# A change to a kernel

A Trainium2 kernel in raw Bass. Each change is traced through the code before it is run; then its result is given, and at the end why.

## The inputs

From the reference program:

~~~python
kernel_name = 'mk_cond_seq_d1_seqx_r2_d9c5c8'
~~~

The reference program's inputs, by name, type and shape:

~~~text
x: float32 [2, 2048, 512]
cond_1024: float32 [2, 512]
L0_cond_Wc: float32 [512, 3072]
L0_cond_bc: float32 [3072]
L0_cond_Wq: float32 [512, 512]
L0_cond_bq: float32 [512]
L0_cond_Wk: float32 [512, 512]
L0_cond_bk: float32 [512]
L0_cond_Wv: float32 [512, 512]
L0_cond_bv: float32 [512]
L0_cond_Wo: float32 [512, 512]
L0_cond_bo: float32 [512]
L0_cond_W1: float32 [512, 2048]
L0_cond_b1: float32 [2048]
L0_cond_W2: float32 [2048, 512]
L0_cond_b2: float32 [512]
~~~

## The kernel

This version passes the check below. Parts that the changes do not touch are left out, as marked.

~~~python
import concourse.bass as bass
from concourse import mybir
from contextlib import ExitStack
F32 = mybir.dt.float32
F32R = mybir.dt.float32r
ALU = mybir.AluOpType
ACT = mybir.ActivationFunctionType
AX = mybir.AxisListType
P = 128
B, S, H = 2, 2048, 512
NH = 16
DH = H // NH
# ... lines 13 to 15 left out
HPG = P // DH
G = NH // HPG
TOK = 512
TT = TOK // P
NBLK = B * S // TOK
BPB = S // TOK
NKT = S // P
# ... lines 23 to 32 left out
class Shared:
    def __init__(self, nc, ctx):
        def sb(name, shape):
            return ctx.enter_context(nc.sbuf_tensor(name, shape, F32))
        self.ident = sb("ident", [P, P])
        self.ones = sb("ones", [P, P])
# ... lines 39 to 46 left out
        self.inv_rows = nc.dram_tensor("inv_rows", [HPG, TOK], F32, kind="Internal").ap()
# ... lines 48 to 52 left out
def load_stacked(sp, dst, src, parts, group, tok, done):
    for r, part in enumerate(parts):
        sp.dma_start(dst[r * DH:(r + 1) * DH, :, :].bitcast(F32),
                     src[bass.ds(group, 1), :, part, tok:tok + TOK].rearrange("a (h c) n -> c (a h) n", c=DH)).then_inc(done, 16)
def project(nc, sh, x, c, Wc, bc, Wq, bq, Wk, bk, Wv, bv, b1, bo, b2):
    with ExitStack() as ctx:
        def sb(name, shape, dt=F32):
            return ctx.enter_context(nc.sbuf_tensor(name, shape, dt))
        def pb(name, shape):
            return ctx.enter_context(nc.psum_tensor(name, shape, F32))
        def sem(name):
            return ctx.enter_context(nc.semaphore(name))
# ... lines 65 to 167 left out
        def _(pool):
# ... lines 169 to 172 left out
            pool.memset(sh.ones[:, :], 1.0).then_inc(const_ready, 1)
# ... lines 174 to 188 left out
        def _(v):
            steps = [0]
            def after(ins):
                steps[0] += 1
                ins.then_inc(dve, 1)
                v.wait_ge(dve, steps[0])
            def norm(k, i, q):
# ... lines 196 to 205 left out
                v.tensor_scalar(var_eps[:, :], mv[:, :, 1], EPS, None, ALU.add).then_inc(stats_ready, 1)
# ... lines 207 to 228 left out
            after(v.tensor_copy(sh.vecs[:, :], c_bank[:, 0:ROWS]))
            v.tensor_scalar(sh.bq_scaled[:, :], sh.vecs[:, ROW_BQ:ROW_BQ + KT], 1.0 / DH, None, ALU.mult).then_inc(vecs_ready, 1)
            v.wait_ge(const_ready, 5)
            after(v.tensor_reduce(select[:, :], sh.ident[:, :].rearrange("p (s r) -> p r s", s=KT)[:, 0:B, :], AX.X, ALU.add))
            for b in range(B):
                last = v.tensor_scalar(select_wide[:, b, :], sh.ones[:, :], select[:, b:b + 1], None, ALU.mult)
            last.then_inc(select_ready, 1)
            norm(0, 0, 0)
            def mod_columns(e, column, one):
                v.wait_ge(g_done, RESULTS[e] + 1)
                part = PARTS[e]
                for b in range(B):
                    last = v.tensor_tensor(sh.mod[:, b, column:column + KT], g_bank[:, :].rearrange("p (t b) -> p b t", t=H // 2)[:, b, 0:KT],
                                           sh.vecs[:, ROW_BC + part * KT:ROW_BC + (part + 1) * KT], ALU.add)
                if one:
                    after(last)
                    last = v.tensor_scalar(sh.mod[:, :, column:column + KT], sh.mod[:, :, column:column + KT], 1.0, None, ALU.add)
                last.then_inc(g_taken, 1)
            def gate(e, b):
# ... lines 248 to 250 left out
                after(v.tensor_tensor(sh.gates[:, b, gate, :], g_bank[:, :], bc_wide[:, wide, :], ALU.add))
                v.tensor_tensor(sh.gates[:, b, bias, :], sh.gates[:, b, gate, :], bc_wide[:, 2 + wide, :], ALU.mult).then_inc(g_taken, 1)
            def result(e, b):
                if e == 2:
                    mod_columns(e, SHIFT_MLP, False)
                elif e == 3:
# ... lines 257 to 266 left out
            for n in (1, 2):
                after(high_w(n))
                v.tensor_tensor(w_lo[:, n, :, :], w_raw[n], w_hi[:, n, :, :].bitcast(F32), ALU.subtract).then_inc(w_split[n], 1)
            def body(k, i, q, has_next):
                if has_next:
                    norm(k + 1, i + q, 1 - q)
                split_qk(k, range(N_QK // 2))
                if has_next:
                    split_xm(k + 1, 1 - q)
                split_qk(k, range(N_QK // 2, N_QK))
# ... lines 277 to 286 left out
        def _(act):
# ... lines 288 to 302 left out
            def take_qk(k, ms):
                for m in ms:
# ... lines 305 to 307 left out
                    if m % 2 == 0:
                        ins = act.activation(qk[:, 0, :], mm_bank[m % 4][:, :], ACT.Identity,
                                             scale=1.0 / DH, bias=sh.bq_scaled[:, g:g + 1])
                    else:
                        ins = act.activation(qk[:, 1, :], mm_bank[m % 4][:, :], ACT.Identity,
                                             bias=sh.vecs[:, ROW_BK + g:ROW_BK + g + 1])
                    ins.then_inc(mm_taken, 1)
            def body(k, next_b, has_next):
                if not has_next:
                    for m in range(N_QK // 2):
                        take_qk(k, (m,))
                        for at, e in ROWS_AT:
                            if at == m:
                                take_rows(e)
                else:
                    take_qk(k, range(N_QK // 2))
                if has_next:
                    modulate(k + 1, next_b)
                take_qk(k, range(N_QK // 2, N_QK))
                for t in range(TT):
                    act.wait_ge(mm_done, 1 + PER_BLOCK * k + N_QK + t + 1)
                    act.wait_ge(v_stored[t % 2], 16 * (k * TT // 2 + t // 2) + 1)
                    act.activation(v_out[:, t % 2, :], mm_bank[(N_QK + t) % 4][:, :], ACT.Copy).then_inc(mm_taken, 1)
# ... lines 331 to 361 left out
                pe.matmul(g_bank[:, :], select_wide[:, b, :], c_part[:, e % 2, :], start=True, stop=True).then_inc(g_done, 1)
            def transposes(k, q):
                pe.wait_ge(xn_ready, k + 1)
                for t in range(KT):
                    pe.wait_ge(t_taken, KT * k + t + 1)
                    for s in range(TT):
                        last = pe.transpose(t_bank[t % 2][:, s * P:(s + 1) * P], xb[:, q, s, t * P:(t + 1) * P], sh.ident[:, :])
                    last.then_inc(t_done, 1)
            def three(bank, hi_l, lo_l, hi_r, lo_r):
                for t in range(KT):
                    pe.matmul(bank, hi_l(t), hi_r(t), start=(t == 0), stop=False)
                    pe.matmul(bank, hi_l(t), lo_r(t), start=False, stop=False)
                    last = pe.matmul(bank, lo_l(t), hi_r(t), start=False, stop=(t == KT - 1))
                last.then_inc(mm_done, 1)
            def products(k, q, ms):
                for m in ms:
                    pe.wait_ge(mm_taken, PER_BLOCK * k + m + 1)
                    pe.wait_ge(w_split[m % 2 if m < N_QK else 2], 1)
                    bank = mm_bank[m % 4][:, :]
                    if m < N_QK:
                        n, g = m % 2, m // 2
                        three(bank, lambda t: w_hi[:, n, t, g * P:(g + 1) * P], lambda t: w_lo[:, n, t, g * P:(g + 1) * P],
                              lambda t: xm_hi[:, q, t, :], lambda t: xm_lo[:, q, t, :])
                    else:
                        s = m - N_QK
                        three(bank, lambda t: xm_hi[:, q, t, s * P:(s + 1) * P], lambda t: xm_lo[:, q, t, s * P:(s + 1) * P],
                              lambda t: w_hi[:, 2, t, :], lambda t: w_lo[:, 2, t, :])
            def body(k, q, has_next):
                pe.wait_ge(xm_split, 2 + KT * (k + 1))
                products(k, q, range(N_QK // 2))
                if has_next:
                    transposes(k + 1, 1 - q)
                products(k, q, range(N_QK // 2, PER_BLOCK))
            pe.wait_ge(silu_ready, 1)
            part_rows(0)
            pe.wait_ge(select_ready, 1)
            part_columns(0)
            part_rows(1)
            part_columns(1)
            transposes(0, 0)
            for i in range(0, NBLK // 2 - 1):
                for q in range(2):
                    body(2 * i + q, q, True)
            body(NBLK - 2, 0, True)
            pe.wait_ge(xm_split, 2 + KT * NBLK)
            for m in range(PER_BLOCK):
                products(NBLK - 1, 1, (m,))
                for at, e in ROWS_AT:
                    if at == m:
                        part_rows(e)
                for at, e, b in RESULT_AT:
                    if at == m:
                        part_columns(e) if e < 4 else part_wide(e, b)
STACK = 3 * DH
Q_PARTS, K_PARTS = (0, 0, 1), (0, 1, 0)
N_IT = B * G * BPB
# ... lines 418 to 423 stand in the diff
            return ctx.enter_context(nc.sbuf_tensor(name, shape, dt))
        def pb(name, shape):
            return ctx.enter_context(nc.psum_tensor(name, shape, F32))
        def sem(name):
            return ctx.enter_context(nc.semaphore(name))
        km_space, qm_space = [*sh.space[1:3], *late.space[0:2]], [sh.space[0], late.space[2]]
        km = [t.parts for t in km_space]
        ks = sb("ks", [STACK + 1, HPG, S], F32R)
# ... lines 432 to 439 stand in the diff
        y_raw = sb("y_raw", [P, 2, TOK])
        d_raw, inv = sb("d_raw", [P, TOK]), sb("inv", [P, TOK])
        d_small, inv_small = sb("d_small", [P, HPG * TOK // P]), sb("inv_small", [P, HPG * TOK // P])
        y_out = sb("y_out", [P, 2, TOK])
        s_bank = [pb(f"s_bank{n}", [P, TOK]) for n in range(3)]
        y_bank = pb("y_bank", [P, TOK])
        d_bank = pb("d_bank", [P, TOK])
        m_bank = [pb(f"m_bank{n}", [P, TOK]) for n in range(3)]
        km_in = [sem(f"km_in{c}") for c in range(BPB)]
        ks_in = [sem(f"ks_in{c}") for c in range(BPB)]
        v_in = [sem(f"v_in{c}") for c in range(BPB)]
        qm_in = [sem(f"qm_in{u}") for u in range(2)]
# ... lines 452 to 459 stand in the diff
        m_done, m_taken, neg_ready = sem("m_done"), sem("m_taken"), sem("neg_ready")
        wo_in, next_in = sem("wo_in"), sem("next_in")
        LEAD = 12
        N_QUAD, N_SC = N_PAIR // 2, HPG * NKT
        M_USES = N_MAX + 1
        BEFORE = 3
        def place(i, n):
            return n + (1 if n >= BEFORE or (isinstance(i, int) and i == 0) else 0)
        def place_transposed(i):
            return 0 if isinstance(i, int) and i == N_IT - 1 else BEFORE
        def max_done(i, n):
            return M_USES * i + place(i, n)
        def transposed_done(i):
            return M_USES * (i + 1) + place_transposed(i)
        TAKEN = 3
        def before(at):
            return 2 if at < 2 else 3
        block = ctx.enter_context(nc.Block())
        @block.sync
        def _(sp):
            def load_km(group, c):
                load_stacked(sp, km[c], sh.k_parts, K_PARTS, group, c * TOK, km_in[c])
            def load_ks(group, c):
                load_stacked(sp, ks[:, :, c * TOK:(c + 1) * TOK], sh.k_parts, K_PARTS, group, c * TOK, ks_in[c])
            def load_v(group, c):
                row, col = sp.snap(group // G * S + c * TOK), sp.snap(group % G * P)
                sp.dma_start(vs[:, c * CHUNK:(c + 1) * CHUNK, :],
                             sh.v_rows[bass.ds(row, TOK), bass.ds(col, P)].rearrange("(t p) n -> p t n", p=P)).then_inc(v_in[c], 16)
            def load_qm(group, qt):
                u = qt % 2
                load_stacked(sp, qm[u], sh.q_parts, Q_PARTS, group, qt * TOK, qm_in[u])
            def load_qs(group, qt):
                u = qt % 2
                load_stacked(sp, qs[u], sh.q_parts, Q_PARTS, group, qt * TOK, qs_in[u])
            def load_row(u):
                sp.dma_start(qs[u][STACK:STACK + 1, :, :].rearrange("a h n -> a (h n)").bitcast(F32),
                             neg_max_row[:, :].bitcast(F32)).then_inc(row_in[u], 16)
            def iteration(group, qt, last_group):
                i = BPB * group + qt
                following = [(group + (qt + d) // BPB, (qt + d) % BPB) for d in (1, 2)]
                there = [not (last_group and qt + d >= BPB) for d in (1, 2)]
                if there[1]:
                    sp.wait_ge(m_done, max_done(i, N_MAX - 1))
                    load_qm(*following[1])
                if there[0]:
                    sp.wait_ge(s_done, 1 + N_SC * i)
                    load_qs(*following[0])
                for c in range(BPB - 1 if qt == BPB - 1 else BPB):
                    if qt == BPB - 2 and not last_group:
                        sp.wait_ge(m_done, max_done(i + 1, HPG * TT * (c + 1) - 1))
                        load_km(group + 1, c)
                    if qt == BPB - 1 and not last_group:
                        sp.wait_ge(s_done, 1 + N_SC * i + HPG * CHUNK * (c + 1))
                        load_ks(group + 1, c)
                        sp.wait_ge(av_done, 4 + NKT * i + CHUNK * (c + 1))
                        load_v(group + 1, c)
                if there[0]:
                    sp.wait_ge(m_taken, TAKEN + transposed_done(i + 1))
                    load_row((qt + 1) % 2)
                if qt == BPB - 1 and not last_group:
                    c = BPB - 1
                    sp.wait_ge(s_done, 1 + N_SC * (i + 1))
                    load_ks(group + 1, c)
                    sp.wait_ge(av_done, 4 + NKT * (i + 1))
                    load_v(group + 1, c)
            for c in (2, 3):
                load_km(0, c)
            load_qm(0, 1)
            load_qs(0, 0)
            for c in range(BPB):
                load_ks(0, c)
                load_v(0, c)
            sp.dma_start(late.wo[:, :, :], Wo.rearrange("(t p) n -> p t n", p=P)).then_inc(wo_in, 16)
            sp.wait_ge(m_taken, TAKEN + transposed_done(0))
            load_row(0)
            for group in range(0, B * G - 1):
                for qt in range(BPB):
                    iteration(group, qt, False)
            for qt in range(BPB - 1):
                iteration(B * G - 1, qt, True)
            sp.wait_ge(m_done, max_done(N_IT - 1, N_MAX - 1))
            for c in range(BPB):
                cols = slice(c * MLP // 4, (c + 1) * MLP // 4)
                sp.dma_start(km_space[c].plain[:, :, :], W1[:, cols].rearrange("(t p) n -> p t n", p=P)).then_inc(next_in, 16)
            sp.wait_ge(y_stored[0], 1 + 16 * ((G - 1) * BPB // 2 + 1))
            sp.dma_start(qm_space[0].plain[:, :, :], sh.y_cols[0:G, :, 0:TOK].rearrange("g p n -> p g n")).then_inc(next_in, 16)
            sp.dma_start(qm_space[1].plain[:, :, :], x[0, 0:TOK, :].rearrange("(t p) d -> p t d", p=P)).then_inc(next_in, 16)
            iteration(B * G - 1, BPB - 1, True)
            sp.wait_ge(next_in, 16 * (BPB + 2))
            sp.wait_ge(wo_in, 16)
            for u in range(2):
# ... lines 551 to 580 stand in the diff
                act.wait_ge(av_done, 4 + NKT * (i + 1))
                act.wait_ge(y_normed, i + 1)
                act.activation(y_raw[:, u, :], y_bank[:, :], ACT.Copy).then_inc(y_taken, 1)
            def take_sums(i):
                act.wait_ge(d_done, 2 + N_QUAD * (i + 1))
                act.wait_ge(d_moved, 16 * i + 1)
                act.activation(d_raw[:, :], d_bank[:, :], ACT.Copy).then_inc(d_taken, 1)
            def move_sums(i):
                act.wait_ge(d_taken, 1 + i + 1)
                act.dma_start(d_small[:, :], d_raw[0:P:DH, :]).then_inc(d_moved, 16)
            def store_inv(i):
                act.wait_ge(small_ready, i + 1)
                act.wait_ge(inv_in, 16 * i + 1)
                act.dma_start(sh.inv_rows, inv_small[:, :]).then_inc(inv_stored, 16)
            def load_inv(i):
                act.wait_ge(inv_stored, 16 * (i + 1) + 1)
                act.wait_ge(y_normed, 2 + i)
                act.dma_start(inv[:, :], sh.inv_rows.rearrange("h (a n) -> h a n", a=1).broadcast_to([HPG, DH, TOK])).then_inc(inv_in, 16)
            def store_y(i, u):
                group, tok = act.snap(i // BPB), act.snap(i % BPB * TOK)
# ... lines 601 to 617 stand in the diff
                    if t == 5 and has_prev:
                        move_sums(i - 1)
                    if t == 8 and has_prev:
                        store_inv(i - 1)
                    if t == 10 and has_prev:
                        load_inv(i - 1)
                    if t == 14 and has_prev:
                        store_y(i - 1, 1 - u)
            body(0, 0, False)
            for j in range(0, N_IT // 2 - 2):
# ... lines 628 to 634 stand in the diff
        @block.vector
        def _(v):
            def maximum(i, u, n):
                c, hs = n // (HPG * TT), n % (HPG * TT)
                v.wait_ge(m_done, max_done(i, n))
                v.tensor_reduce(part_max[:, u, hs, c:c + 1], m_bank[place(i, n) % 3][:, :], AX.X, ALU.max).then_inc(m_taken, 1)
            def negative(i, u):
                v.wait_ge(m_taken, TAKEN + max_done(i, N_MAX - 1))
                v.tensor_reduce(neg_max[:, :], part_max[:, u, :, :], AX.X, ALU.max, negate=True).then_inc(neg_ready, 1)
            def as_row(i, row_before=None):
                v.wait_ge(m_done, transposed_done(i))
# ... lines 646 to 656 stand in the diff
                v.wait_ge(inv_stored, 16 * i + 1)
                v.reciprocal(inv_small[:, :], d_small[:, :]).then_inc(small_ready, 1)
            def invert_last(n):
                if n == 0:
                    v.wait_ge(d_taken, 1 + N_IT)
                s = slice(n * QUARTER, (n + 1) * QUARTER)
                v.reciprocal(inv[:, s], d_raw[:, s]).then_inc(inv_ready, 1)
            def normalise(i, u, inv_there):
                v.wait_ge(y_taken, 1 + i + 1)
                v.wait_ge(y_stored[u], 16 * (i // 2) + 1)
# ... lines 667 to 693 stand in the diff
            for n in range(BEFORE):
                maximum(1, 1, n)
            as_row(0)
            for n in range(BEFORE, LEAD):
                maximum(1, 1, n)
            body(0, 0, False, 2)
            for j in range(0, N_IT // 2 - 2):
                body(2 * j + 1, 1, True, 2)
# ... lines 702 to 725 stand in the diff
        @block.tensor
        def _(pe):
            def max_product(i, u, n):
                c, h, s = n // (HPG * TT), n // TT % HPG, n % TT
                if n == 0:
                    pe.wait_ge(qm_in[u], 16 * 3 * (i // 2 + 1))
                if n % (HPG * TT) == 0:
                    pe.wait_ge(km_in[c], 16 * 3 * (i // BPB + 1))
                pe.wait_ge(m_taken, TAKEN + max_done(i, n) - before(place(i, n)))
                pe.matmul(m_bank[place(i, n) % 3][:, :], qm[u][0:STACK, h, s * P:(s + 1) * P], km[c][0:STACK, h, :],
                          start=True, stop=True).then_inc(m_done, 1)
            def max_transpose(i):
                pe.wait_ge(neg_ready, i + 1)
                pe.wait_ge(m_taken, TAKEN + transposed_done(i) - before(place_transposed(i)))
                pe.transpose(m_bank[place_transposed(i) % 3][0:HPG * TT, 0:P], neg_max[:, :], sh.ident[:, :]).then_inc(m_done, 1)
            def scores(i, u, t, h):
                if h == 0 and t % CHUNK == 0:
                    pe.wait_ge(ks_in[t // CHUNK], 16 * 3 * (i // BPB + 1))
# ... lines 744 to 800 stand in the diff
                max_product(1, 1, n)
            max_transpose(0)
# ... lines 803 to 817 stand in the diff
            return ctx.enter_context(nc.sbuf_tensor(name, shape, dt))
        def pb(name, shape):
            return ctx.enter_context(nc.psum_tensor(name, shape, F32))
        def sem(name):
            return ctx.enter_context(nc.semaphore(name))
        w1_raw = [t.plain for t in (*sh.space[1:3], *late.space[0:2])]
        w2_raw = sb("w2_raw", [P, MT, H])
        w1_hi, w1_lo = sb("w1_hi", [P, 2, KT, P], F32R), sb("w1_lo", [P, 2, KT, P], F32R)
        w2_hi, w2_lo = sb("w2_hi", [P, 2, H], F32R), sb("w2_lo", [P, 2, H], F32R)
        wo_hi, wo_lo = sb("wo_hi", [P, KT, H], F32R), sb("wo_lo", [P, KT, H], F32R)
        yb = sh.space[0].plain
        y_hi, y_lo = sb("y_hi", [P, KT, TOK], F32R), sb("y_lo", [P, KT, TOK], F32R)
        xb = [late.space[2].plain, sb("xb2", [P, TT, H])]
        stats, mv = sb("stats2", [P, TT, 6]), sb("mv2", [P, TT, 2])
        var_eps, rstd, neg_half = sb("var_eps2", [P, TT]), sb("rstd2", [P, TT]), sb("neg_half2", [P, TT])
        xn = late.wo
        xm = sb("xm2", [P, KT, TOK])
        xm_hi, xm_lo = sb("xm2_hi", [P, KT, TOK], F32R), sb("xm2_lo", [P, KT, TOK], F32R)
        h = sb("h", [P, 2, TOK])
        h_hi, h_lo = sb("h_hi", [P, 2, TOK], F32R), sb("h_lo", [P, 2, TOK], F32R)
        gated = sb("gated", [P, TT, H])
        acc_bank = [pb(f"acc_bank{t}", [P, H]) for t in range(TT)]
        up_bank = [pb(f"up_bank{n}", [P, TOK]) for n in range(2)]
        o_bank = pb("o_bank", [P, H])
        t_bank = pb("t_bank", [P, TOK])
        w2_in = [sem(f"w2_in{c}") for c in range(4)]
        y_in = [sem(f"y_in{g}") for g in range(G)]
        first_o, first_t = acc_bank, [up_bank[0], t_bank, o_bank, up_bank[1]]
        x_in = [sem(f"x2_in{q}") for q in range(2)]
        stored = [sem(f"stored{q}") for q in range(2)]
        wo_hi_ready, wo_split, half_ready = sem("wo_hi_ready"), sem("wo_split"), sem("half_ready")
        y_biased, y_split, y_hi_step = sem("y_biased"), sem("y_split"), sem("y_hi_step")
        x_biased, wo_done, wo_taken, gated_step, x1_step = sem("x_biased"), sem("wo_done"), sem("wo_taken"), sem("gated_step"), sem("x1_step")
        norm_step, stats_seen, stats_ready, rstd_ready, xn_ready, x1_biased = (
            sem("norm_step2"), sem("stats_seen2"), sem("stats_ready2"), sem("rstd_ready2"), sem("xn_ready2"), sem("x1_biased"))
        t_done, t_taken, xm_hi_step, xm_split = sem("t_done2"), sem("t_taken2"), sem("xm_hi_step"), sem("xm_split2")
        up_done, up_taken, h_hi_step, h_split, down_done = sem("up_done"), sem("up_taken"), sem("h_hi_step"), sem("h_split"), sem("down_done")
        w1_hi_ready, w1_split, w2_hi_ready, w2_split = sem("w1_hi_ready"), sem("w1_split"), sem("w2_hi_ready"), sem("w2_split")
        acc_taken, acc_step, out_ready = sem("acc_taken"), sem("acc_step"), sem("out_ready")
        x_blocks = x.rearrange("b (n t p) d -> (b n) p t d", t=TT, p=P)
        out_blocks = out.rearrange("b (n t p) d -> (b n) t p d", t=TT, p=P)
        block = ctx.enter_context(nc.Block())
        def gate(b, which):
            return sh.gates[:, bass.ds(b, 1), which, :].rearrange("p a n -> p (a n)")
        @block.sync
        def _(sp):
            def load_y(k):
                group, tok = sp.snap(k // BPB * G), sp.snap(k % BPB * TOK)
                for g in range(G):
                    sp.dma_start(yb[:, g, :], sh.y_cols[bass.ds(group + g, 1), :, bass.ds(tok, TOK)].rearrange("a p n -> p (a n)")).then_inc(y_in[g], 16)
            for c in range(4):
                sp.dma_start(w2_raw[:, c * MT // 4:(c + 1) * MT // 4, :],
                             W2[c * MLP // 4:(c + 1) * MLP // 4, :].rearrange("(j p) n -> p j n", p=P)).then_inc(w2_in[c], 16)
            sp.dma_start(xb[1][:, :, :], x_blocks[1]).then_inc(x_in[1], 16)
            sp.wait_ge(y_split, KT)
            load_y(1)
            def body(k, i, q, load_next):
                if load_next:
                    sp.wait_ge(y_split, KT * (k + 2))
                    load_y(k + 2)
                for t in range(TT):
                    sp.wait_ge(out_ready, TT * k + t + 1)
                    sp.dma_start(out_blocks[k, t], xb[q][:, t, :]).then_inc(stored[q], 16)
                if load_next:
                    sp.wait_ge(stored[q], 16 * TT * (i + 1))
                    sp.dma_start(xb[q][:, :, :], x_blocks[k + 2]).then_inc(x_in[q], 16)
# ... lines 884 to 891 left out
        def _(pool):
# ... lines 893 to 899 left out
            def bias_x(i, q, b, t):
                if t == 0:
                    pool.wait_ge(x_in[q], 16 * (i + 1))
                pool.tensor_tensor(xb[q][:, t, :], xb[q][:, t, :], gate(b, GBO), ALU.add).then_inc(x_biased, 1)
# ... lines 904 to 906 left out
            def bias_x1(k, q, b, t):
                if t == 0:
                    pool.wait_ge(xn_ready, k + 1)
                pool.tensor_tensor(xb[q][:, t, :], xb[q][:, t, :], gate(b, GB2), ALU.add).then_inc(x1_biased, 1)
# ... lines 911 to 917 left out
            def body(k, i, q, b, has_next):
                for j in range(MT):
                    n = MT * k + j
                    if has_next or j < MT - 2:
                        split_w1(n + 2, (j + 2) % MT)
                    if has_next or j < MT - 1:
                        split_w2(n + 1, (j + 1) % MT)
                    if has_next:
                        if 2 <= j < 2 + TT:
                            bias_x(i, 1 - q, b, j - 2)
                        if j == 8:
                            root(k + 1)
                        if 9 <= j < 9 + TT:
                            bias_x1(k + 1, 1 - q, b, j - 9)
# ... lines 932 to 947 left out
        def _(v):
# ... lines 949 to 955 left out
            def residual(k, q, b, t, bank=o_bank):
# ... lines 957 to 961 left out
                v.tensor_tensor(xb[q][:, t, :], xb[q][:, t, :], gated[:, t, :], ALU.add).then_inc(x1_step, 1)
                v.wait_ge(x1_step, n + 1)
                v.bn_stats(stats[:, t, :], xb[q][:, t, :]).then_inc(norm_step, 1)
            def variance(k):
# ... lines 966 to 971 left out
                v.tensor_scalar(var_eps[:, :], mv[:, :, 1], EPS, None, ALU.add).then_inc(stats_ready, 1)
            def normalise(k, q):
                v.wait_ge(rstd_ready, k + 1)
                for t in range(TT):
                    last = v.tensor_scalar(xn[:, t, :], xb[q][:, t, :], mv[:, t, 0:1], rstd[:, t:t + 1], ALU.subtract, ALU.mult)
                last.then_inc(xn_ready, 1)
# ... lines 978 to 1001 left out
            def result(k, q):
                v.wait_ge(x1_biased, TT * (k + 1))
                v.wait_ge(acc_taken, 4 + TT * (k + 1))
                for t in range(TT):
                    v.tensor_tensor(xb[q][:, t, :], xb[q][:, t, :], gated[:, t, :], ALU.add).then_inc(out_ready, 1)
# ... lines 1007 to 1013 left out
            def body(k, q, b, next_b, has_next):
                for j in range(1, MT):
                    parts_for(k, j, has_next or j < MT - 2, has_next or j < MT - 1)
                    if has_next:
                        if j in (1, 2):
                            split_y(k + 1, range((j - 1) * G // 2, j * G // 2))
                        if 3 <= j < 3 + TT:
                            residual(k + 1, 1 - q, next_b, j - 3)
                        if j == 7:
                            variance(k + 1)
                        if j == 8:
                            normalise(k + 1, 1 - q)
                if has_next:
                    split_xm(k + 1)
                result_gated(k, b)
                if has_next:
                    parts_for(k + 1, 0)
                result(k, q)
# ... lines 1032 to 1037 left out
            normalise(0, 0)
# ... lines 1039 to 1065 left out
            def body(k, next_b, has_next):
                for j in range(MT):
                    gelu(MT * k + j, j)
                    if has_next and j == 0:
                        bias_y(k + 1)
                    if has_next and 10 <= j < 10 + KT:
                        modulate(k + 1, next_b, j - 10)
# ... lines 1073 to 1081 left out
        def _(pe):
            def three(bank, first, last, hi_l, lo_l, hi_r, lo_r):
                pe.matmul(bank, hi_l, hi_r, start=first, stop=False)
# ... lines 1085 to 1126 left out
            def body(k, has_next):
                for j in range(MT):
                    up(k, j)
                    if j:
                        down(k, j - 1)
                    if has_next and 3 <= j < 3 + TT:
                        project_out(k + 1, j - 3)
                    if has_next and 10 <= j < 10 + KT:
                        transposes(k + 1, j - 10)
                down(k, MT - 1)
# ... lines 1137 to 1148 left out
        sh = Shared(nc, ctx)
# ... lines 1150 to 1168 left out
~~~

## The check

Each version is built for the chip and then run in the instruction-level simulator with its race detector on. The run must end, and the outputs must be finite and agree with the reference within bounds. A version can fail by a data race, a semaphore race, a deadlock, NaN or inf, wrong values, a read of memory that it has not written, or a refusal by the build. The simulator fills memory that was never written with NaN and refuses most reads of bytes that still belong to an earlier tile.

## Change 1, to the kernel above

~~~diff
--- before.py
+++ after.py
@@ -418,6 +418,8 @@
 N_MAX = BPB * HPG * TT
 CHUNK = TOK // P
 N_PAIR = NKT // 2
+N_TILES = N_IT * NKT
+RING = 5
 def attend(nc, sh, late, x, Wo, W1):
     with ExitStack() as ctx:
         def sb(name, shape, dt=F32):
@@ -432,8 +434,9 @@
         qm = [t.parts for t in qm_space]
         qs = [sb(f"qs{u}", [STACK + 1, HPG, TOK], F32R) for u in range(2)]
         vs = sb("vs", [P, NKT, P])
-        probs = sb("probs", [P, 4, HPG, TOK])
-        pair_sum = sb("pair_sum", [P, 2, 2, HPG, TOK])
+        probs = sb("probs", [P, RING, HPG, TOK])
+        low_sum = sb("low_sum", [P, 4, 2, TOK])
+        high_sum = sb("high_sum", [P, 2, 2, TOK])
         part_max = sb("part_max", [P, 2, HPG * TT, BPB])
         neg_max = sb("neg_max", [P, HPG * TT])
         neg_max_row = sb("neg_max_row", [HPG * TT, P], F32R)
@@ -452,8 +455,11 @@
         qs_in = [sem(f"qs_in{u}") for u in range(2)]
         row_in = [sem(f"row_in{u}") for u in range(2)]
         ones_row = sem("ones_row")
-        s_done, p_done, av_done, pair_ready, d_done = sem("s_done"), sem("p_done"), sem("av_done"), sem("pair_ready"), sem("d_done")
-        quad_low, quad_high, pair_low = sem("quad_low"), sem("quad_high"), sem("pair_low")
+        s_done, p_done, av_done, d_done = sem("s_done"), sem("p_done"), sem("av_done"), sem("d_done")
+        low_ready, high_step, last_low_ready = sem("low_ready"), sem("high_step"), sem("last_low_ready")
+        LAST = N_TILES // 4 - NKT // 4
+        def lows(c, n):
+            return (low_ready, 2 * c + n) if c < LAST else (last_low_ready, 2 * (c - LAST) + n)
         y_taken, d_taken, y_normed, inv_ready = sem("y_taken"), sem("d_taken"), sem("y_normed"), sem("inv_ready")
         d_moved, small_ready, inv_stored, inv_in = sem("d_moved"), sem("small_ready"), sem("inv_stored"), sem("inv_in")
         y_stored = [sem(f"y_stored{u}") for u in range(2)]
@@ -551,30 +557,38 @@
                 sp.wait_ge(y_stored[u], 1 + 16 * N_IT // 2)
         @block.gpsimd
         def _(pool):
-            for s, n in ((s_done, 1), (p_done, 2), (av_done, 4), (pair_ready, 2), (d_done, 2), (y_taken, 1),
+            for s, n in ((s_done, 1), (p_done, 2), (av_done, 4), (d_done, 2), (y_taken, 1),
                          (d_taken, 1), (y_normed, 2), (m_taken, TAKEN), (d_moved, 1), (inv_stored, 1), (inv_in, 1),
                          (y_stored[0], 1), (y_stored[1], 1)):
                 pool.sem_inc(s, n)
             for s in (km_in[0], km_in[1], qm_in[0]):
                 pool.sem_inc(s, 16 * 3)
             pool.memset(ks[STACK:STACK + 1, :, :].bitcast(F32), 1.0).then_inc(ones_row, 1)
-            def body(i, last):
-                for j in range(N_PAIR):
-                    q, half = j // 2, j % 2
-                    if half == 0:
-                        pool.wait_ge(d_done, N_QUAD * i + q + 1)
-                    for r in (1,) if last else (0, 1):
-                        pool.wait_ge(p_done, 2 + N_SC * i + HPG * (2 * j + 1) + 2 * r + 2)
-                        ins = pool.tensor_tensor(pair_sum[:, q % 2, half, 2 * r:2 * r + 2, :], probs[:, 2 * j % 4, 2 * r:2 * r + 2, :],
-                                                 probs[:, (2 * j + 1) % 4, 2 * r:2 * r + 2, :], ALU.add)
-                    ins.then_inc(pair_ready, 1)
-                    if half == 1:
-                        pool.wait_ge(pair_ready, 2 + N_PAIR * i + j + 1)
-                        pool.tensor_tensor(pair_sum[:, q % 2, 0, 2:4, :], pair_sum[:, q % 2, 0, 2:4, :],
-                                           pair_sum[:, q % 2, 1, 2:4, :], ALU.add).then_inc(quad_high, 1)
-            for i in range(0, N_IT - 1):
-                body(i, False)
-            body(N_IT - 1, True)
+            def low(c, half):
+                first = 4 * c + 2 * half
+                pool.wait_ge(d_done, c + 1)
+                pool.wait_ge(p_done, 2 + HPG * (first + 1) + 2)
+                pool.tensor_tensor(low_sum[:, (2 * c + half) % 4, :, :], probs[:, first % RING, 0:2, :],
+                                   probs[:, (first + 1) % RING, 0:2, :], ALU.add).then_inc(low_ready, 1)
+            def high_first(c):
+                pool.wait_ge(d_done, c + 1)
+                pool.wait_ge(p_done, 2 + HPG * (4 * c + 2))
+                pool.tensor_tensor(high_sum[:, c % 2, :, :], probs[:, 4 * c % RING, 2:4, :],
+                                   probs[:, (4 * c + 1) % RING, 2:4, :], ALU.add).then_inc(high_step, 1)
+            def high_more(c, r):
+                pool.wait_ge(p_done, 2 + HPG * (4 * c + r + 1))
+                pool.wait_ge(high_step, 3 * c + r - 1)
+                pool.tensor_tensor(high_sum[:, c % 2, :, :], high_sum[:, c % 2, :, :],
+                                   probs[:, (4 * c + r) % RING, 2:4, :], ALU.add).then_inc(high_step, 1)
+            for c in range(N_TILES // 4):
+                with_low = c < LAST
+                if with_low:
+                    low(c, 0)
+                high_first(c)
+                high_more(c, 2)
+                if with_low:
+                    low(c, 1)
+                high_more(c, 3)
         @block.scalar
         def _(act):
             def take_y(i, u):
@@ -601,17 +615,19 @@
                 act.wait_ge(y_normed, 2 + i + 1)
                 act.dma_start(sh.y_cols[bass.ds(group, 1), :, bass.ds(tok, TOK)].rearrange("a p n -> p (a n)"),
                               y_out[:, u, :]).then_inc(y_stored[u], 16)
-            def body(i, u, has_prev, last=False):
+            def slot_free(tile):
+                c, r = tile // 4, tile % 4
+                act.wait_ge(av_done, 4 + tile + 1)
+                act.wait_ge(*lows(c, 1 + r // 2))
+                act.wait_ge(high_step, 3 * c + max(r, 1))
+            def body(i, u, has_prev):
                 for t in range(NKT):
                     for h in range(HPG):
                         act.wait_ge(s_done, 1 + N_SC * i + HPG * t + h + 1)
-                        if h == 0:
-                            act.wait_ge(av_done, NKT * i + t + 1)
-                            act.wait_ge(pair_ready, N_PAIR * i + t // 2 + 1)
-                            if last and t >= 4:
-                                act.wait_ge(pair_low, t // 2 - 1)
-                        act.activation(probs[:, t % 4, h, :], s_bank[(HPG * t + h) % 3][:, :], ACT.Exp).then_inc(p_done, 1)
-                    if t == 0 and has_prev:
+                        if h == 0 and NKT * i + t >= RING:
+                            slot_free(NKT * i + t - RING)
+                        act.activation(probs[:, (NKT * i + t) % RING, h, :], s_bank[(HPG * t + h) % 3][:, :], ACT.Exp).then_inc(p_done, 1)
+                    if t == 2 and has_prev:
                         take_y(i - 1, 1 - u)
                     if t == 4 and has_prev:
                         take_sums(i - 1)
@@ -628,7 +644,7 @@
                 body(2 * j + 1, 1, True)
                 body(2 * j + 2, 0, True)
             for i in range(N_IT - 3, N_IT):
-                body(i, i % 2, True, i == N_IT - 1)
+                body(i, i % 2, True)
             take_y(N_IT - 1, 1)
             take_sums(N_IT - 1)
             store_y(N_IT - 1, 1)
@@ -646,11 +662,7 @@
                 if row_before is not None:
                     v.wait_ge(*row_before)
                 v.tensor_copy(neg_max_row[:, :], m_bank[place_transposed(i) % 3][0:HPG * TT, 0:P]).then_inc(m_taken, 1)
-            def quad(i, q):
-                v.wait_ge(pair_ready, 2 + N_PAIR * i + 2 * q + 2)
-                v.tensor_tensor(pair_sum[:, q % 2, 0, 0:2, :], pair_sum[:, q % 2, 0, 0:2, :],
-                                pair_sum[:, q % 2, 1, 0:2, :], ALU.add).then_inc(quad_low, 1)
-            QUAD_AT, INVERT_AT, NORMALISE_AT = (44, 60, 10, 28), 40, 59
+            INVERT_AT, NORMALISE_AT = 40, 59
             QUARTER = TOK // 4
             def invert_small(i):
                 v.wait_ge(d_moved, 16 * (i + 1) + 1)
@@ -667,27 +679,23 @@
                 v.wait_ge(*inv_there)
                 v.tensor_tensor(y_out[:, u, :], y_raw[:, u, :], inv[:, :], ALU.mult).then_inc(y_normed, 1)
             def body(i, u, has_prev, ahead):
-                after = {(1, QUAD_AT[0]): [lambda: quad(i, 0)], (1, QUAD_AT[1]): [lambda: quad(i, 1)], (2, QUAD_AT[2]): [lambda: quad(i, 2)]}
-                if has_prev:
-                    after[1, QUAD_AT[3]] = [lambda: quad(i - 1, 3)]
-                    after[1, INVERT_AT] = [lambda: invert_small(i - 1)]
-                    after[1, NORMALISE_AT] = [lambda: normalise(i - 1, 1 - u, (inv_in, 16 * i + 1))]
-                def step(d, n):
-                    if d <= ahead:
-                        maximum(i + d, (u + d) % 2, n)
-                    for work in after.get((d, n), ()):
-                        work()
                 for n in range(LEAD, N_MAX):
-                    step(1, n)
+                    if ahead >= 1:
+                        maximum(i + 1, 1 - u, n)
+                    if has_prev and n == INVERT_AT:
+                        invert_small(i - 1)
+                    if has_prev and n == NORMALISE_AT:
+                        normalise(i - 1, 1 - u, (inv_in, 16 * i + 1))
                 if ahead >= 1:
                     negative(i + 1, 1 - u)
                 if ahead >= 2:
                     for n in range(BEFORE):
-                        step(2, n)
+                        maximum(i + 2, u, n)
                 if ahead >= 1:
                     as_row(i + 1, (row_in[u], 16 * (i // 2 + 1)))
-                for n in range(BEFORE if ahead >= 2 else 0, LEAD):
-                    step(2, n)
+                if ahead >= 2:
+                    for n in range(BEFORE, LEAD):
+                        maximum(i + 2, u, n)
             for n in range(N_MAX):
                 maximum(0, 0, n)
             negative(0, 0)
@@ -702,24 +710,19 @@
                 body(2 * j + 2, 0, True, 2)
             for i in range(N_IT - 3, N_IT - 1):
                 body(i, i % 2, True, N_IT - 1 - i)
-            def last_pair(j):
-                q, half = j // 2, j % 2
-                v.wait_ge(p_done, 2 + N_SC * (N_IT - 1) + HPG * (2 * j + 1) + 2)
-                v.wait_ge(d_done, N_QUAD * (N_IT - 1) + q + 1)
-                v.tensor_tensor(pair_sum[:, q % 2, half, 0:2, :], probs[:, 2 * j % 4, 0:2, :], probs[:, (2 * j + 1) % 4, 0:2, :],
-                                ALU.add).then_inc(pair_low, 1)
-            def last_quad(q):
-                for j in (2 * q, 2 * q + 1):
-                    last_pair(j)
-                v.wait_ge(pair_low, 2 * q + 2)
-                quad(N_IT - 1, q)
-            quad(N_IT - 2, 3)
-            last_quad(0)
-            invert_small(N_IT - 2)
-            last_quad(1)
-            last_quad(2)
-            normalise(N_IT - 2, 0, (inv_in, 16 * (N_IT - 1) + 1))
-            last_quad(3)
+            def last_low(c, half):
+                first = 4 * c + 2 * half
+                v.wait_ge(d_done, c + 1)
+                v.wait_ge(p_done, 2 + HPG * (first + 1) + 2)
+                v.tensor_tensor(low_sum[:, (2 * c + half) % 4, :, :], probs[:, first % RING, 0:2, :],
+                                probs[:, (first + 1) % RING, 0:2, :], ALU.add).then_inc(last_low_ready, 1)
+            for q in range(N_QUAD):
+                for half in range(2):
+                    last_low(LAST + q, half)
+                if q == 1:
+                    invert_small(N_IT - 2)
+                if q == 2:
+                    normalise(N_IT - 2, 0, (inv_in, 16 * (N_IT - 1) + 1))
             for n in range(4):
                 invert_last(n)
             normalise(N_IT - 1, 1, (inv_ready, 4))
@@ -744,57 +747,57 @@
                 n = HPG * t + h
                 pe.wait_ge(p_done, 2 + N_SC * i + n + 1 - (1 if n == 0 else 3))
                 pe.matmul(s_bank[n % 3][:, :], ks[:, h, t * P:(t + 1) * P], qs[u][:, h, :], start=True, stop=True).then_inc(s_done, 1)
-            def times_v(i, t):
+            def times_v(tile):
+                i, t = tile // NKT, tile % NKT
                 if t % CHUNK == 0:
                     pe.wait_ge(v_in[t // CHUNK], 16 * (i // BPB + 1))
                 if t == 0:
                     pe.wait_ge(y_taken, i + 1)
-                pe.wait_ge(p_done, 2 + N_SC * i + HPG * (t + 1))
+                pe.wait_ge(p_done, 2 + HPG * (tile + 1))
                 for h in range(HPG):
-                    last = pe.matmul(y_bank[h * DH:(h + 1) * DH, :], vs[:, t, h * DH:(h + 1) * DH], probs[:, t % 4, h, :],
+                    last = pe.matmul(y_bank[h * DH:(h + 1) * DH, :], vs[:, t, h * DH:(h + 1) * DH], probs[:, tile % RING, h, :],
                                      start=(t == 0), stop=(t == NKT - 1))
                 last.then_inc(av_done, 1)
-            def sums(i, q):
+            def sums(c):
+                i, q = c // N_QUAD, c % N_QUAD
                 if q == 0:
                     pe.wait_ge(d_taken, i + 1)
-                pe.wait_ge(quad_low, N_QUAD * i + q + 1)
-                pe.wait_ge(quad_high, N_QUAD * i + q + 1)
-                for h in range(HPG):
-                    last = pe.matmul(d_bank[h * DH:(h + 1) * DH, :], sh.ones[:, 0:DH], pair_sum[:, q % 2, 0, h, :],
-                                     start=(q == 0), stop=(q == N_QUAD - 1))
+                pe.wait_ge(*lows(c, 2))
+                pe.wait_ge(high_step, 3 * c + 3)
+                for h in range(2):
+                    pe.matmul(d_bank[h * DH:(h + 1) * DH, :], sh.ones[:, 0:DH], low_sum[:, 2 * c % 4, h, :],
+                              start=(q == 0), stop=False)
+                for h in range(2, HPG):
+                    pe.matmul(d_bank[h * DH:(h + 1) * DH, :], sh.ones[:, 0:DH], high_sum[:, c % 2, h - 2, :],
+                              start=(q == 0), stop=(q == N_QUAD - 1))
+                for h in range(2):
+                    last = pe.matmul(d_bank[h * DH:(h + 1) * DH, :], sh.ones[:, 0:DH], low_sum[:, (2 * c + 1) % 4, h, :],
+                                     start=False, stop=(q == N_QUAD - 1))
                 last.then_inc(d_done, 1)
-            LATE = 2
-            def body(i, u, has_prev, ahead):
+            def max_step(i, u, s):
+                n = LEAD + s
+                if n < N_MAX:
+                    if i + 1 < N_IT:
+                        max_product(i + 1, 1 - u, n)
+                elif i + 2 < N_IT:
+                    max_product(i + 2, u, n - N_MAX)
+                if n == N_MAX + BEFORE - 1 and i + 1 < N_IT:
+                    max_transpose(i + 1)
+            def block_end(b):
+                if b >= 1:
+                    times_v(2 * b - 2)
+                    times_v(2 * b - 1)
+                if b >= 3 and b % 2 == 1:
+                    sums((b - 3) // 2)
+            def body(i, u):
                 pe.wait_ge(qs_in[u], 16 * 3 * (i // 2 + 1))
                 pe.wait_ge(row_in[u], 16 * (i // 2 + 1))
-                left = []
-                if ahead >= 1:
-                    left = [lambda n=n: max_product(i + 1, 1 - u, n) for n in range(LEAD, N_MAX)]
-                if ahead >= 2:
-                    left += [lambda n=n: max_product(i + 2, u, n) for n in range(BEFORE)]
-                if ahead >= 1:
-                    left += [lambda: None] * (BEFORE if ahead == 1 else 0) + [lambda: max_transpose(i + 1)]
-                if ahead >= 2:
-                    left += [lambda n=n: max_product(i + 2, u, n) for n in range(BEFORE, LEAD)]
-                def some_more(n):
-                    for step in left[:n]:
-                        step()
-                    del left[:n]
                 for t in range(NKT):
                     for h in range(HPG):
                         scores(i, u, t, h)
-                        some_more(1)
-                    if t > 0:
-                        times_v(i, t - 1)
-                    elif has_prev:
-                        times_v(i - 1, NKT - 1)
-                    if t % 4 == 0:
-                        q = t // 4 - LATE
-                        if q >= 0:
-                            sums(i, q)
-                        elif has_prev:
-                            sums(i - 1, N_QUAD + q)
-                some_more(len(left))
+                        max_step(i, u, HPG * t + h)
+                    if t % 2 == 1:
+                        block_end((NKT * i + t) // 2)
             for n in range(N_MAX):
                 max_product(0, 0, n)
             for n in range(BEFORE):
@@ -803,15 +806,11 @@
             for n in range(BEFORE, LEAD):
                 max_product(1, 1, n)
             pe.wait_ge(ones_row, 1)
-            body(0, 0, False, 2)
-            for j in range(0, N_IT // 2 - 2):
-                body(2 * j + 1, 1, True, 2)
-                body(2 * j + 2, 0, True, 2)
-            for i in range(N_IT - 3, N_IT):
-                body(i, i % 2, True, min(2, N_IT - 1 - i))
-            times_v(N_IT - 1, NKT - 1)
-            for q in range(N_QUAD - LATE, N_QUAD):
-                sums(N_IT - 1, q)
+            for i in range(N_IT):
+                body(i, i % 2)
+            times_v(N_TILES - 2)
+            times_v(N_TILES - 1)
+            sums(N_TILES // 4 - 1)
 def feed_forward(nc, sh, late, x, W2, out):
     with ExitStack() as ctx:
         def sb(name, shape, dt=F32):
~~~

### Trace

**1. The hunks in order.**
- Constants: `N_TILES` = 32·16 = 512 and `RING = 5`.
- Buffers: `probs` goes from 4 to 5 slots. `pair_sum` gives way to `low_sum` (4 slots × 2 heads) and `high_sum` (2 × 2).
- Semaphores: `pair_ready`, `quad_low`, `quad_high`, `pair_low` go. `low_ready`, `high_step`, `last_low_ready` come. `LAST` = 128 − 4 = 124.
- Pool: per four-tile group c, pair sums for heads 0,1 (c < 124) and a chained sum for heads 2,3.
- Scalar: `slot_free`, ring index, `take_y` moved from t == 0 to t == 2.
- Vector: `quad` removed; `last_low` for c = 124..127.
- Tensor: `times_v` and `sums` take global indices, run at `block_end`; `max_step` replaces the `left` list.

**2. Space and names.** `pair_sum` was 2·2·4·512·4 = 32768 bytes per partition. `low_sum` is 16384, `high_sum` 8192, and the extra `probs` slot 8192, which sums to 32768. The net change is zero. The removed names appear in no remaining printed line of `attend`, and the semaphore count falls by one.

**3. Overwriting a `probs` slot.** Does `slot_free` cover every reader? Tile 4c+r is read by `times_v`, a low addition and a high addition.
- `av_done` starts at 4, so `4 + tile + 1` means `times_v(tile)` has finished.
- `lows(c, 1 + r // 2)` gives 2c+1 for r = 0,1 and 2c+2 for r = 2,3, the addition that reads that pair.
- `3 * c + max(r, 1)` gives 3c+1 for r = 0,1 (`high_first`), 3c+2 for r = 2 and 3c+3 for r = 3.

The exp of tile 5 waits for tile 0: av 5, `low_ready` 1, `high_step` 1. Tile 511 waits for 506 = 4·126+2: `last_low_ready` 2·2+2 = 6, `high_step` 380. The wait stands at h == 0 and covers all four heads. Tiles 0..4 have no earlier owner. Closed.

**4. Reading `probs`.** `p_done` starts at 2. `low` waits `2 + HPG*(first+1) + 2`: all of `first` and heads 0,1 of `first+1`, exactly what it reads. `high_first` waits for both whole tiles, and `high_more` for all of tile 4c+r. `times_v` waits `2 + HPG*(tile+1)`. All use the global tile modulo 5, as the exp does.

**5. The sum buffers.** `d_done` starts at 2, so `wait_ge(d_done, c + 1)` means `sums(0..c-2)` have finished. `low_sum` slots 2c%4 and (2c+1)%4, and `high_sum` slot c%2, were last read by `sums(c-2)`. Its increment is on its last matmul, and the Trainium skill's TensorE page states that matmuls complete in program order, so that increment covers the earlier ones.

The chain in `high_sum` waits on `high_step`: `3*c + r - 1` is 3c+1 before r = 2 and 3c+2 before r = 3. This meets the GPSIMD page's warning that consecutive Pool instructions are not a barrier.

At the hand-over, Vector's `last_low(124,0)` writes slot 0 after `d_done` 125, hence after `sums(122)`, which itself waited for Pool's write. Separate semaphores keep Pool and Vector increments apart, so no threshold can be met by a mix.

**6. PSUM accumulation.** For q == 0 the first `low_sum` matmuls start heads 0,1 and the `high_sum` matmuls start heads 2,3. The second `low_sum` pair has start=False. Each head owns one 32-partition quadrant, and the PSUM page confines the clearing to bank × written quadrants, so heads do not clear one another. Over q = 0..3 every tile is added once. The values stand.

**7. Can Tensor and Scalar block each other?** At block b Tensor issues scores for 2b, 2b+1, then `times_v(2b-2)`, `(2b-1)`. Exp 2b+1 needs `times_v(2b-4)`, issued in block b−1. Exp 2b needs 2b−5, earlier still. The scores of 2b+1 wait at most for exps three scores back.

Pool: exp 4c+7 needs the second low pair, which needs only exp 4c+3. Pool group c needs `sums(c-2)`, issued at b = 2c−1, after the scores of tile 4c−1, well before exp 4c+5 asks for group c. No cycle.

**8. Results crossing iterations.**
- `times_v(16i-1)` is at b = 8i, after t = 1. `take_y(i-1)` runs after exp t = 2. `times_v(16i)` waits `y_taken` i+1 at the end of t = 3. Scores of t = 3 come after exp t = 2 can run, so the order holds, and `y_bank` is not overwritten before its read.
- `sums(4i-1)` is at b = 8i+1, t = 3; `take_sums(i-1)` at t = 4; `sums(4i)` at b = 8i+3, t = 7, after `d_taken` i+1. Consistent.

**9. The sync queue.** With c = 3 at the end of a head group, sync waits `av_done` 4+16(i+1), now met only after scores t = 0,1 of the next iteration. Does that starve them? `load_qs`, `load_ks` for chunks 0..2 and `load_row` all precede that wait. Chunk 2's wait for `times_v(16i+11)` is met at t = 13. So the scores have what they need.

**10. `max_step`.** n = 12..63 are products for i+1; n = 64..66 are products 0..2 for i+2, then the transpose; n = 67..75 are products 3..11. The Vector order `maximum` 12..63, `negative`, 0..2, `as_row`, 3..11 matches. For i = 30 no products for 32 exist and the transpose still comes at s = 54, with place 0, directly after product 63. For i = 31 nothing is issued.

**11. The tail.** Vector runs `last_low(124)`, `last_low(125)`, then `invert_small(30)`. The second needs exp t = 7 and `sums(123)` (t = 3). `invert_small` needs `move_sums(30)` at t = 5. Scalar blocks on `small_ready` at t = 8, after exp t = 7, so it is served. `last_low(126)` needs `sums(124)` and exp t = 11; `normalise(30)` needs the load at t = 10; `store_y(30)` waits at t = 14. `last_low(127)` needs `sums(125)` at b = 253 and exp 511, whose slot needs group 126. Then `sums(126)` at b = 255, and `sums(127)` last. `take_sums(31)` sees `d_done` 130 = 2+128. All counts are reached.

**12. Legality.** The new additions take SBUF float32 inputs starting at partition 0, no PSUM on Pool. Matmul operands keep their shapes.

**13. Weighing.** No step leaves a fault. The riskiest access is the exp overwriting a ring slot with three consumers on up to three engines; `act.wait_ge(high_step, 3 * c + max(r, 1))`, with the `av_done` and `lows` waits, closes it. The forecast is a pass, with residual risk in the dense cross-engine waiting.

Verdict before the run: it passes the check (chance of passing: 88 in 100).

### Result

The version passed the check. It also gave the right result on a Trainium2 chip.

## Why change 1 passed

A near version failed with a semaphore race:

~~~text
SemaphoreRace: Activation (I-11531) waits for semaphore $170 low_ready >= 248, which can be met by Pool (I-5529) (incremented it to 248) and also by DVE (I-16161) (incremented it to 249): on hardware the wait may pass after either.
~~~

From that version to this one:

~~~diff
--- before.py
+++ after.py
@@ -457,5 +457,8 @@
         ones_row = sem("ones_row")
         s_done, p_done, av_done, d_done = sem("s_done"), sem("p_done"), sem("av_done"), sem("d_done")
-        low_ready, high_step = sem("low_ready"), sem("high_step")
+        low_ready, high_step, last_low_ready = sem("low_ready"), sem("high_step"), sem("last_low_ready")
+        LAST = N_TILES // 4 - NKT // 4
+        def lows(c, n):
+            return (low_ready, 2 * c + n) if c < LAST else (last_low_ready, 2 * (c - LAST) + n)
         y_taken, d_taken, y_normed, inv_ready = sem("y_taken"), sem("d_taken"), sem("y_normed"), sem("inv_ready")
         d_moved, small_ready, inv_stored, inv_in = sem("d_moved"), sem("small_ready"), sem("inv_stored"), sem("inv_in")
@@ -579,5 +582,5 @@
                                    probs[:, (4 * c + r) % RING, 2:4, :], ALU.add).then_inc(high_step, 1)
             for c in range(N_TILES // 4):
-                with_low = c < N_TILES // 4 - N_QUAD
+                with_low = c < LAST
                 if with_low:
                     low(c, 0)
@@ -616,5 +619,5 @@
                 c, r = tile // 4, tile % 4
                 act.wait_ge(av_done, 4 + tile + 1)
-                act.wait_ge(low_ready, 2 * c + 1 + r // 2)
+                act.wait_ge(*lows(c, 1 + r // 2))
                 act.wait_ge(high_step, 3 * c + max(r, 1))
             def body(i, u, has_prev):
@@ -713,8 +716,8 @@
                 v.wait_ge(p_done, 2 + HPG * (first + 1) + 2)
                 v.tensor_tensor(low_sum[:, (2 * c + half) % 4, :, :], probs[:, first % RING, 0:2, :],
-                                probs[:, (first + 1) % RING, 0:2, :], ALU.add).then_inc(low_ready, 1)
+                                probs[:, (first + 1) % RING, 0:2, :], ALU.add).then_inc(last_low_ready, 1)
             for q in range(N_QUAD):
                 for half in range(2):
-                    last_low(N_QUAD * (N_IT - 1) + q, half)
+                    last_low(LAST + q, half)
                 if q == 1:
                     invert_small(N_IT - 2)
@@ -760,5 +763,5 @@
                 if q == 0:
                     pe.wait_ge(d_taken, i + 1)
-                pe.wait_ge(low_ready, 2 * c + 2)
+                pe.wait_ge(*lows(c, 2))
                 pe.wait_ge(high_step, 3 * c + 3)
                 for h in range(2):
~~~

The pass depends most delicately on the hand-over of the low-head sums from Pool to DVE. Pool makes them for `c < LAST`, that is groups 0 to 123, and so increments 2·124 = 248 times. DVE makes groups 124 to 127.

In the near version both engines incremented `low_ready`. A wait for group 123's second half asks for 2·123 + 2 = 248. The message says that Pool's increment to 248 can meet it, and so can DVE's. The code does not order them: `last_low(124, 0)` waits for `d_done` 125, which proves only `sums(122)`, and for exps of tiles 496 and 497. The exp of 497 reuses tile 492's slot, which needs `low_ready` 247. So DVE can add one while Pool's 248th increment is still missing. Scalar could then likely overwrite tile 494 while Pool reads it (not run).

The passing version has DVE increment `last_low_ready`, and `lows(c, n)` sends waits for groups from `LAST` on to it with `2 * (c - LAST) + n`. Each of these two semaphores then has one incrementing engine. The replaced kernel kept its DVE pair sums apart too, on `pair_low`. The rule is that an increment which a wait did not count, and which can meet the wait in place of one that it counted, must be ordered after that wait or after the increments that it counted; the message reports a breach of it.

The trace in hindsight. Step 5 decided it: it saw that separate semaphores keep Pool and Vector apart, which is what the near version lacked.

Step 4 says the wait of `low` covers "exactly what it reads"; it covers all four heads of `first`, of which only heads 0 and 1 are read. Step 7 is right that the scores of tile 2b+1 wait "at most for exps three scores back", but it leaves out the first score of an iteration, which belongs to an even tile: at n = 0 the wait is `2 + N_SC * i`, so all earlier exps, the one directly before included. Neither point changes the outcome: exp 16i−1 needs `times_v(16i-6)`, issued in block 8i−2.

Other recounted values stand, 6 and 380 for tile 511 and 130 for `d_done` among them. The pass settles the absence of a deadlock in the tail.

To carry over. When the last part of a counted job moves to another engine, check whether a wait near the hand-over count can be met by the new engine's increment before the old engine's last one; if nothing orders that increment after the old engine's last one or after the wait, they race, and a semaphore for each engine removes the race.
